# A change to a kernel

A Trainium2 kernel in raw Bass. Each change is traced through the code before it is run; then its result is given, and at the end why.

## The inputs

The reference program's inputs, by name, type and shape:

~~~text
x: float32 [2, 256, 512]
ctx_4096: float32 [2, 512, 512]
L0_attn_norm_w: float32 [512]
L0_attn_in_proj_w: float32 [18560, 512]
L0_attn_conv_w: float32 [10240, 4]
L0_attn_conv_b: float32 [10240]
L0_attn_dt_bias: float32 [128]
L0_attn_A_log: float32 [128]
L0_attn_Dp: float32 [128]
L0_attn_gnorm_w: float32 [8192]
L0_attn_out_proj_w: float32 [512, 8192]
L0_xattn_x1_scale: float32 [1]
L0_xattn_x1_zp: float32 [1]
L0_xattn_x2_scale: float32 [1]
L0_xattn_x2_zp: float32 [1]
L0_ffn_up: float32 [16, 32, 128]
L0_ffn_down: float32 [16, 128, 32]
L0_ffn_perm: int32 [512]
~~~

## The kernel

This version passes the check below. Parts that the changes do not touch are left out, as marked.

~~~python
from contextlib import ExitStack
import concourse.bass as bass
from concourse import mybir
F32 = mybir.dt.float32
F32R = mybir.dt.float32r
BF16 = mybir.dt.bfloat16
I32 = mybir.dt.int32
ALU = mybir.AluOpType
ACT = mybir.ActivationFunctionType
AX_X = mybir.AxisListType.X
P = 128
BATCH, SEQ, D = 2, 256, 512
TOK = BATCH * SEQ
TT = TOK // P
DK = D // P
GROUPS, HEADS, HD = 8, 128, 64
GH = HEADS // GROUPS
INNER = HEADS * HD
GC = INNER // GROUPS
CT = GC // P
NIN = 2 + 2 * CT
NCONV = 2 + CT
TAPS = 4
PAR = TAPS + 1
EPS = 1e-5
W_RING, RAW_RING = 6, 3
WO_RING, RAWO_RING = 4, 2
CTX = 512
FH, FD, FM = 16, 32, 128
MAGIC = 1.5 * 2.0 ** 23
def since(base, i, ring):
    return base + max(i + 1 - ring, 0)
def wait(eng, sem, value):
    if isinstance(value, int) and value <= 0:
        return
    eng.wait_ge(sem, value)
def decoder_layer(nc, x, ctx_in, w_in, w_dt, w_out, conv_par, norm_w, dt_bias, a_log, d_skip,
                  gnorm, quant, up, down, perm, perm_by_part, out):
    acs_dram = nc.dram_tensor("acs_parts", [3, HEADS, TOK], BF16, kind="Internal").ap()
    with ExitStack() as ctx:
        def sb(name, shape, dt=F32):
            return ctx.enter_context(nc.sbuf_tensor(name, shape, dt))
        def psum(name, shape):
            return ctx.enter_context(nc.psum_tensor(name, shape, F32))
        def sem(name):
            return ctx.enter_context(nc.semaphore(name))
        res = sb("res", [P, TT, D])
# ... lines 48 to 87 left out
        half = sb("half", [P, 2, TT])
        stats = sb("stats", [P, TT, 6])
        mv = sb("mv", [P, TT, 2])
        rstd = sb("rstd", [P, TT])
# ... lines 92 to 94 left out
        qs = sb("qs", [P, 4])
        qd = sb("qd", [P, 8])
        qa = sb("qa", [P, TT])
        qb = sb("qb", [P, TT])
        rowq = sb("rowq", [P, TT])
# ... lines 100 to 179 left out
        s_uph = sem("up_hi_done")
        s_upl = sem("up_lo_done")
        s_cq = sem("q2_sums_ready")
        s_ev = sem("variance_ready")
        s_ep = sem("rstd_ready")
        s_aff = sem("quant_scales")
        s_x1 = sem("norm_scaled")
        s_q1 = sem("norm_quantised")
# ... lines 188 to 191 left out
        s_rq = sem("row_terms_ready")
        s_pr = sem("product_ready")
        s_px = sem("row_terms_added")
# ... lines 195 to 221 left out
        e1 = hdt[:, 2:4, :].rearrange("p a (b n) -> p (a b) n", b=2)
        q1 = eA[:, 0, :, :].rearrange("p a n -> p (a n)").bitcast(BF16).rearrange("p (t d) -> p t d", t=TT)
# ... lines 224 to 227 left out
        up_raw = rawo[:, 0, :].rearrange("p (a m) -> p a m", a=DK)
        up_hi, up_lo = (a[:, :, :].rearrange("p k (j m) -> p k j m", j=4) for a in (wo_hi, wo_lo))
# ... lines 230 to 235 left out
        def out_bank(t):
            return ps_in[:, t - 2, :] if t >= 2 else ps_o[:, t, :]
        def feature_bank(k):
            return (ps_df[:, 0, :], ps_df[:, 1, :], ps_y[:, :], ps_t[:, :])[k]
        def permuted_bank(k):
            return (ps_in if k < 2 else ps_o)[:, k % 2, :]
        def df_bank(m, t, k):
            if isinstance(m, int) and m == last_m and t:
                return (ps_df[:, 0, :], ps_df[:, 1, :], ps_t[:, :])[k]
            return ps_df[:, (3 * t + k) % 2, :]
        def wide_bank(i):
            return permuted_bank(i % 4)
        def turned_bank(k):
            return (ps_df if k < 2 else ps_o)[:, k % 2, :]
        def first_tiles(n):
            if isinstance(n, int) and n < 2:
                return range(W_RING) if n == 0 else range(0)
            return range(4)
        def step_tiles(n, t):
            if isinstance(n, int) and n == 0:
                return range(W_RING + 2 * t, W_RING + 2 * t + 2)
            return range(4 + 2 * t, min(4 + 2 * t + 2, NIN))
        def out_tile_at(t):
            return {0: 2, 1: 3, 3: 4, 4: 5, 5: 6, 6: 7}.get(t)
        def diagonal(bank, k):
            return bank.rearrange("p (b i) -> p b i", b=BATCH)[:, :, 0:P] if k < 2 else bank
        def bank_in(n, i):
            if isinstance(n, int) and n == 0 and i % 4 >= 2:
                return ps_o[:, i % 2, :]
            return ps_in[:, i % 2, :]
        loops = GROUPS
        last_m = GROUPS - 1
        block = ctx.enter_context(nc.Block())
        @block.sync
        def _(sp):
            for t in range(TT):
                sp.dma_start(res[:, t, :], x[t * P:(t + 1) * P, :]).then_inc(s_x[t], 16)
            loads = [(nw[:, :], norm_w), (hcol[:, 0:1], dt_bias), (hcol[:, 1:2], a_log), (d2[:, :], d_skip),
                     (gn_in[:, :], gnorm), (convp[:, :, :], conv_par),
# ... lines 275 to 280 left out
            def rows(g):
                for q in range(4):
                    src = acs_dram[:, bass.ds(g * GH + 4 * q, 4), :]
                    sp.dma_start(mov[32 * q:32 * q + 3, :, :], src).then_inc(s_rows, 16)
                    sp.dma_start(sta[32 * q + 3:32 * q + 6, :, :], src).then_inc(s_rows, 16)
            def load_in(n, i):
                wait(sp, s_lo, since(NIN * n, i, RAW_RING))
                sp.dma_start(raw[:, i % RAW_RING, :], w_in[bass.ds(n, 1), i, :, :]
                             .rearrange("a p c -> (a p) c")).then_inc(s_raw[i % RAW_RING], 16)
            def load_out(m, q):
                wait(sp, s_olo, since(CT * m, q, RAWO_RING))
                sp.dma_start(rawo[:, q % RAWO_RING, :], w_out[bass.ds(m, 1), q, :, :]
                             .rearrange("a p c -> (a p) c")).then_inc(s_rawo[q % RAWO_RING], 16)
# ... lines 294 to 321 left out
            def load_context(blocks):
                for c in blocks:
                    sp.dma_start(ctx_raw[c], ctx_in[c // DK, (c % DK) * P:(c % DK + 1) * P, :])\
                      .then_inc(s_ctx[c], 16)
            sp.wait_ge(s_lo, NIN * GROUPS)
            load_context((0, 1, 2))
            load_out(last_m, 0)
            load_out(last_m, 1)
            sp.wait_ge(s_conv, NCONV * GROUPS)
            sp.wait_ge(s_gate, CT * GROUPS)
# ... lines 332 to 334 left out
            for q in range(2, CT):
                load_out(last_m, q)
            sp.wait_ge(s_olo, CT * GROUPS)
            sp.dma_start(up_raw, up).then_inc(s_ffw, 16)
            sp.dma_start(down_sb, down).then_inc(s_ffw, 16)
            for t in range(TT):
                sp.wait_ge(s_store, t + 1)
                sp.dma_start(out[t * P:(t + 1) * P, :], res[:, t, :]).then_inc(s_out, 16)
            sp.wait_ge(s_out, 16 * TT)
        @block.gpsimd
        def _(pool):
            pool.memset(ident[:, :], 0.0).then_inc(s_pp, 1)
            pool.memset(half[:, :, :], -0.5).then_inc(s_pp, 1)
            pool.memset(keep[:, :], 0.25).then_inc(s_pp, 1)
            pool.memset(sel[:, :], 1.0).then_inc(s_pp, 1)
# ... lines 350 to 365 left out
            pool.wait_ge(s_var, 2)
            pool.tensor_tensor(rstds[:, :, :], rstds[:, :, :], half[:, :, :], ALU.pow).then_inc(s_rst, 1)
            def split_in(n, i):
                pool.wait_ge(s_hi, NIN * n + i + 1)
                wait(pool, s_in, since(NIN * n, i, W_RING))
                pool.tensor_tensor(w_lo[:, i % W_RING, :], raw[:, i % RAW_RING, :],
                                   w_hi[:, i % W_RING, :].bitcast(F32), ALU.subtract).then_inc(s_lo, 1)
            def split_out(m, q):
                pool.wait_ge(s_ohi, CT * m + q + 1)
                wait(pool, s_ou, since(CT * m, q, WO_RING))
                pool.tensor_tensor(wo_lo[:, q % WO_RING, :], rawo[:, q % RAWO_RING, :],
                                   wo_hi[:, q % WO_RING, :].bitcast(F32), ALU.subtract).then_inc(s_olo, 1)
            def decays_b(m, t):
                pool.wait_ge(s_exp, 3 * CT * m + 3 * t + 3)
                if t == 0:
                    pool.wait_ge(s_tf, (CT + 2) * (m + 1))
                b = eB[:, t % 2, :, :]
                pool.tensor_tensor(b, b, gmB[:, :, :].rearrange("p b i -> p (b i)").unsqueeze(1)
                                   .broadcast_to([P, 2, BATCH * P]), ALU.mult).then_inc(s_mb, 1)
            def add_square(m, t):
                pool.wait_ge(s_sq, CT * m + t + 1)
                if t > 1:
                    pool.wait_ge(s_sqs, (CT - 1) * m + t - 1)
                pool.tensor_tensor(sqsum[:, :], sqsum[:, :], sq[:, :], ALU.add).then_inc(s_sqs, 1)
            def group_rms(m):
                pool.wait_ge(s_ms, m + 1)
                pool.tensor_tensor(rgrp[:, :], ssum[:, :], half[:, 0, :], ALU.pow).then_inc(s_r, 1)
            def iteration(n, do_in, do_ssd):
                m = n - 1
                if do_in:
                    for i in first_tiles(n):
                        split_in(n, i)
                        if not do_ssd and i == 0:
                            pool.wait_ge(s_pa, 2)
                            pool.tensor_tensor(wo_lo[:, dt_slot, :], wdt_raw, wo_hi[:, dt_slot, :].bitcast(F32),
                                               ALU.subtract).then_inc(s_dtw, 1)
                for t in range(CT):
                    if do_ssd and t + 1 < CT:
# ... lines 404 to 407 left out
                    if not do_ssd and t >= CT - TT:
                        k = t - (CT - TT)
                        pool.wait_ge(s_u, k + 1)
                        pool.tensor_tensor(res[:, k, :], res[:, k, :], u[:, k, :], ALU.add)\
                            .then_inc(s_res, 1)
                    if do_ssd:
                        if t:
                            add_square(m, t)
                        if t >= 4:
                            split_out(m, t - 4)
                if do_ssd:
                    split_out(m, 4)
                    split_out(m, 5)
                    group_rms(m)
                    split_out(m, 6)
                    split_out(m, 7)
                if do_in:
                    decays_b(n, 0)
            iteration(0, True, False)
            iteration(1, True, True)
            with pool.Fori(2, loops) as n:
                iteration(n, True, True)
            for q in range(2):
                split_out(last_m, q)
            for t in range(CT):
                if t + 1 < CT:
                    decays_b(last_m, t + 1)
                if t:
                    add_square(last_m, t)
                if out_tile_at(t):
                    split_out(last_m, out_tile_at(t))
            group_rms(last_m)
            for k in range(2):
                if k == 1:
                    for j in range(4):
                        r = slice(FD * j, FD * (j + 1))
                        pool.wait_ge(s_uph, j + 1)
                        pool.tensor_tensor(up_lo[r, :, j, :], up_raw[r, :, :], up_hi[r, :, j, :].bitcast(F32),
                                           ALU.subtract).then_inc(s_upl, 1)
                    pool.wait_ge(s_upl, 4)
                pool.wait_ge(s_ev, k + 1)
                pool.tensor_tensor(rstd[:, :], rstd[:, :], half[:, 0, :], ALU.pow).then_inc(s_ep, 1)
        @block.scalar
        def _(act):
            def cast_in(n, i):
                act.wait_ge(s_raw[i % RAW_RING], (NIN // RAW_RING * 16) * n + 16 * (i // RAW_RING + 1))
                wait(act, s_in, since(NIN * n, i, W_RING))
                act.activation(w_hi[:, i % W_RING, :], raw[:, i % RAW_RING, :], ACT.Copy).then_inc(s_hi, 1)
            def cast_out(m, q):
                act.wait_ge(s_rawo[q % RAWO_RING], (CT // RAWO_RING * 16) * m + 16 * (q // RAWO_RING + 1))
                wait(act, s_ou, since(CT * m, q, WO_RING))
                act.activation(wo_hi[:, q % WO_RING, :], rawo[:, q % RAWO_RING, :], ACT.Copy).then_inc(s_ohi, 1)
            def conv_dst(c):
                return bc[:, c, :] if c < 2 else hid[:, c - 2, :]
            def tap0(n, c, do_ssd):
                i = c if c < 2 else 2 * c - 1
                act.wait_ge(s_in, NIN * n + i + 1)
                if c == 0:
                    act.wait_ge(s_cur, 2 * n + 1)
                if c < 2:
                    wait(act, s_t, (CT + 2) * n)
                elif do_ssd:
                    act.wait_ge(s_z1, CT * (n - 1) + c - 1)
                act.activation(conv_dst(c), bank_in(n, i), ACT.Identity, scale=curc[:, c * PAR + 3:c * PAR + 4],
                               bias=curc[:, c * PAR + 4:c * PAR + 5]).then_inc(s_tap0, 1)
            def conv_tanh(n, c):
                act.wait_ge(s_taps, NCONV * n + c + 1)
                wait(act, s_conv, since(NCONV * n, c, 2))
                act.activation(th[:, c % 2, :], conv_dst(c), ACT.Tanh, scale=0.5).then_inc(s_cth, 1)
            def gate_tanh(n, t):
                act.wait_ge(s_in, NIN * n + 3 + 2 * t)
                wait(act, s_gate, CT * n + t)
                act.activation(gth[:, :], bank_in(n, 2 + 2 * t), ACT.Tanh, scale=0.5).then_inc(s_gth, 1)
# ... lines 481 to 493 left out
            def z_high_and_square(m, t):
                act.wait_ge(s_z, CT * m + t + 1)
                wait(act, s_ou, CT * m)
                act.activation(z_hi[:, t, :], z[:, t % 2, :], ACT.Copy,
                               scale=curs[:, CT + t:CT + t + 1]).then_inc(s_zhi, 1)
                if t == 0:
                    wait(act, s_ss, m)
                else:
                    wait(act, s_sqs, (CT - 1) * m + t - 1)
                act.activation(sqsum[:, :] if t == 0 else sq[:, :], z[:, t % 2, :],
                               ACT.Square).then_inc(s_sq, 1)
# ... lines 505 to 554 left out
            def dt_exp():
                act.wait_ge(s_dtv, 1)
                act.activation(sp_e, sp_a, ACT.Exp, scale=-1.0).then_inc(s_dta, 1)
            def dt_log():
                act.wait_ge(s_dtv, 2)
                act.activation(sp_l, sp_w, ACT.Ln).then_inc(s_dta, 1)
                act.preload_act_table(ACT.Exp)
                act.wait_ge(s_dta, 2)
                act.activation(sp_r, sp_l, ACT.Exp, scale=-1.0).then_inc(s_dta, 1)
            act.wait_ge(s_par, 16 * 7)
            act.activation(hcol[:, 2:3], hcol[:, 1:2], ACT.Exp).then_inc(s_pa, 1)
            cast_in(0, 0)
            act.wait_ge(s_nT, TT)
            for k in range(DK):
                act.activation(h_hi[:, k, :], turned_bank(k), ACT.Copy, scale=nw[:, k:k + 1]).then_inc(s_nhi, 1)
            act.wait_ge(s_wdt, 16)
            act.activation(wo_hi[:, dt_slot, :], wdt_raw, ACT.Copy).then_inc(s_pa, 1)
            cast_in(0, 1)
            iteration(0, True, False)
            iteration(1, True, True)
            with act.Fori(2, loops) as n:
                iteration(n, True, True)
            cast_out(last_m, 0)
            cast_out(last_m, 1)
            for t in range(CT):
                if t + 1 < CT:
                    exps(last_m, t + 1, (0, 1, 2))
                z_high_and_square(last_m, t)
                if out_tile_at(t):
                    cast_out(last_m, out_tile_at(t))
                act.wait_ge(s_ctx[t], 16)
                act.activation(ctx_raw[t], ctx_raw[t], ACT.Identity, scale=qd[:, 1:2], bias=qs[:, 3:4])\
                   .then_inc(s_cs, 1)
            act.preload_act_table(ACT.Gelu)
            act.wait_ge(s_aff, 1)
            for t in range(TT):
                act.activation(e1[:, t, :], res[:, t, :], ACT.Identity, scale=qa[:, t:t + 1],
                               bias=qb[:, t:t + 1]).then_inc(s_x1, 1)
            act.wait_ge(s_q1t, 1)
            act.activation(q1T[:, 0:2, :].rearrange("p a n -> p (a n)"), ps_y[:, :].bitcast(BF16), ACT.Copy)\
               .then_inc(s_q1a, 1)
            act.wait_ge(s_ffw, 32)
            act.wait_ge(s_ou, CT * GROUPS)
            for w in (wo_hi, wo_lo):
                act.activation(w[:, :, :].rearrange("p a n -> p (a n)"), ones[:, :].broadcast_to([P, WO_RING * D]),
                               ACT.Copy, scale=0.0).then_inc(s_upz, 1)
            act.wait_ge(s_upz, 2)
            for j in range(4):
                r = slice(FD * j, FD * (j + 1))
                act.activation(up_hi[r, :, j, :], up_raw[r, :, :], ACT.Copy).then_inc(s_uph, 1)
            act.wait_ge(s_rq, 1)
            for t in range(TT):
                act.activation(res[:, t, :], res[:, t, :], ACT.Identity, bias=rowq[:, t:t + 1]).then_inc(s_px, 1)
            act.wait_ge(s_ft, 1)
            for k in range(DK):
                act.activation(f_hi[:, k, :], feature_bank(k), ACT.Copy).then_inc(s_fhi, 1)
            for k in range(DK):
                act.wait_ge(s_p, k + 1)
                act.activation(p_hi[:, k, :], permuted_bank(k), ACT.Copy).then_inc(s_phi, 1)
            for h in range(FH):
                act.wait_ge(s_up, h + 1)
                act.activation(gel[h], wide_bank(h), ACT.Gelu).then_inc(s_gl, 1)
        @block.vector
        def _(dve):
            chain = [0]
            def step(ins):
                chain[0] += 1
                ins.then_inc(s_v, 1)
                dve.wait_ge(s_v, chain[0])
            for t in range(TT):
                dve.wait_ge(s_x[t], 16)
                dve.bn_stats(stats[:, t, :], res[:, t, :]).then_inc(s_v, 1)
            for t in range(TT):
                dve.wait_ge(s_v, t + 1)
                dve.bn_aggr(mv[:, t, :], stats[:, t, :]).then_inc(s_v, 1)
            chain[0] = 2 * TT
            dve.wait_ge(s_v, 2 * TT)
            dve.tensor_scalar(rstds[:, 0, :], mv[:, :, 1], EPS, None, ALU.add).then_inc(s_var, 1)
            dve.wait_ge(s_var, 1)
            dve.scalar_tensor_tensor(rstds[:, 1, :], rstds[:, 0, :], EPS, mv[:, :, 1], ALU.mult, ALU.add)\
               .then_inc(s_var, 1)
            dve.wait_ge(s_rst, 1)
            for t in range(TT):
                dve.tensor_scalar(v[:, t, :], res[:, t, :], mv[:, t, 0:1], rstds[:, 1, t:t + 1],
                                  ALU.subtract, ALU.mult).then_inc(s_nt, 1)
            dve.memset(ones[:, :], 1.0)
            dve.memset(ones_b[:, :], 1.0)
# ... lines 642 to 644 left out
            for t in range(TT):
                dve.tensor_scalar(u[:, t, :], res[:, t, :], mv[:, t, 0:1], rstds[:, 0, t:t + 1],
                                  ALU.subtract, ALU.mult).then_inc(s_u, 1)
            dve.wait_ge(s_par, 16 * 7)
            for k in range(DK):
                dve.wait_ge(s_nhi, k + 1)
                dve.scalar_tensor_tensor(h_lo[:, k, :], turned_bank(k), nw[:, k:k + 1],
                                         h_hi[:, k, :].bitcast(F32), ALU.mult, ALU.subtract).then_inc(s_nlo, 1)
            dve.tensor_scalar(skipgn[:, :, CT:2 * CT], gn_in[:, :].rearrange("p (g t) -> p g t", g=GROUPS),
                              0.5, None, ALU.mult)
            dve.wait_ge(s_perm, 32)
            dve.tensor_copy(perm_row[:, :], perm_row_i)
            dve.tensor_copy(perm_col[:, :], perm_col_i[:, :])
            for k in range(2):
                dve.reciprocal(qd[:, k:k + 1], qs[:, 2 * k:2 * k + 1])
                dve.tensor_scalar(qd[:, 2 + k:3 + k], qs[:, 2 * k + 1:2 * k + 2], -128.0, None, ALU.add)
            step(dve.tensor_tensor(qd[:, 4:5], qs[:, 0:1], qs[:, 2:3], ALU.mult))
            dve.scalar_tensor_tensor(qd[:, 5:6], qd[:, 2:3], -1.0, qd[:, 4:5], ALU.mult, ALU.mult)
            dve.tensor_scalar(qd[:, 6:7], qd[:, 2:3], float(D), None, ALU.mult)
            step(dve.scalar_tensor_tensor(qd[:, 7:8], qd[:, 3:4], -1.0, qd[:, 4:5], ALU.mult, ALU.mult))
            def dt_abs():
                dve.wait_ge(s_dt, 1)
                step(dve.tensor_scalar(sp_v, ps_y[:, :], hcol[:, 0:1], None, ALU.add))
                dve.scalar_tensor_tensor(sp_a, sp_v, -1.0, sp_v, ALU.mult, ALU.max).then_inc(s_dtv, 1)
            def dt_w():
                dve.wait_ge(s_dta, 1)
                dve.tensor_scalar(sp_w, sp_e, 1.0, None, ALU.add).then_inc(s_dtv, 1)
                dve.wait_ge(s_dtv, 2)
                step(dve.tensor_scalar(sp_a, sp_w, -1.0, None, ALU.add))
                step(dve.tensor_tensor(sp_c, sp_e, sp_a, ALU.subtract))
            def dt_sum():
                dve.wait_ge(s_dta, 3)
                step(dve.tensor_tensor(sp_c, sp_c, sp_r, ALU.mult))
                step(dve.tensor_tensor(sp_c, sp_c, sp_l, ALU.add))
                dve.scalar_tensor_tensor(dt_h, sp_v, 0.0, sp_c, ALU.max, ALU.add).then_inc(s_dtv, 1)
                dve.wait_ge(s_dtv, 3)
                step(dve.tensor_scalar(r1, dt_h, hcol[:, 2:3], -1.0, ALU.mult, ALU.mult))
            def dt_keep():
                dve.wait_ge(s_dtt, 1)
                dve.tensor_scalar(dtT[:, :, :], ps_y[:, :].rearrange("p (c h) -> p c h", c=TT), 0.5, None,
                                  ALU.mult).then_inc(s_dtT, 1)
                dve.wait_ge(s_dtT, 1)
                dve.tensor_copy(dtg[:, :, :], dtT[:, :, 0:GH]).then_inc(s_cur, 1)
                dve.wait_ge(s_cur, 2)
            def running_sums():
                for b in range(BATCH):
                    seq = slice(b * SEQ, (b + 1) * SEQ)
                    step(dve.tensor_tensor_scan(acs[:, seq], one_row[:, seq], r1[:, seq], 0.0, ALU.mult, ALU.add))
                step(dve.tensor_copy(parts[:, 0, :], acs))
            def other_parts():
                step(dve.tensor_tensor(r1, acs, parts[:, 0, :], ALU.subtract))
                step(dve.tensor_copy(parts[:, 1, :], r1))
                step(dve.tensor_tensor(r2, r1, parts[:, 1, :], ALU.subtract))
                dve.tensor_copy(parts[:, 2, :], r2).then_inc(s_dtv, 1)
            def skip_params():
                dve.wait_ge(s_skip, 1)
                step(dve.tensor_scalar(skipgn[:, :, 0:CT], ps_df[:, 0, 0:GROUPS * CT]
                                       .rearrange("p (g t) -> p g t", g=GROUPS), 0.5, None, ALU.mult))
            def conv_dst(c):
                return bc[:, c, :] if c < 2 else hid[:, c - 2, :]
            def taps(n, c):
# ... lines 706 to 709 left out
                for a in range(1, TAPS):
                    last = dve.scalar_tensor_tensor(y[:, :, a:], src[:, :, 0:SEQ - a],
                                                    curc[:, c * PAR + 3 - a:c * PAR + 4 - a], y[:, :, a:],
                                                    ALU.mult, ALU.add)
                    if a < TAPS - 1:
                        last.then_inc(s_vt, 1)
                        dve.wait_ge(s_vt, (TAPS - 2) * (NCONV * n + c) + a)
                last.then_inc(s_taps, 1)
            def conv_silu(n, c):
                dve.wait_ge(s_cth, NCONV * n + c + 1)
                dve.scalar_tensor_tensor(conv_dst(c), th[:, c % 2, :], 1.0, conv_dst(c), ALU.add, ALU.mult)\
                   .then_inc(s_conv, 1)
            def gated(n, t):
                dve.wait_ge(s_gth, CT * n + t + 1)
                if isinstance(n, int) and n == 0 and t == 6:
                    dve.wait_ge(s_acs, 16)
                dve.scalar_tensor_tensor(gate[:, t, :], gth[:, :], 1.0, bank_in(n, 2 + 2 * t), ALU.add, ALU.mult)\
                   .then_inc(s_gate, 1)
            def turned(n, t):
                dve.wait_ge(s_t, (CT + 2) * n + t + 1)
                dve.tensor_tensor(
                    hdt[:, :, t * P:(t + 1) * P].rearrange("p c (h q) -> p c h q", h=2),
                    ps_t[:, :].rearrange("p (c h q) -> p c h q", c=TT, h=2),
                    dtg[:, :, 2 * t:2 * t + 2].unsqueeze(3).broadcast_to([P, TT, 2, HD]),
                    ALU.mult).then_inc(s_tf, 1)
            def scores(n):
                dve.wait_ge(s_t, (CT + 2) * n + CT + 1)
                src = ps_t[:, :].rearrange("p (b i) -> p b i", b=BATCH)
                dve.tensor_tensor(gmA[:, :, 0:P], src[:, :, 0:P], keep[:, :].unsqueeze(1).broadcast_to([P, BATCH, P]),
                                  ALU.mult)
                dve.tensor_scalar(gmA[:, :, P:SEQ], src[:, :, P:SEQ], 0.25, None, ALU.mult).then_inc(s_tf, 1)
                dve.wait_ge(s_t, (CT + 2) * n + CT + 2)
                dve.tensor_tensor(gmB[:, :, :], ps_t[:, 0:BATCH * P].rearrange("p (b i) -> p b i", b=BATCH),
                                  keep[:, :].unsqueeze(1).broadcast_to([P, BATCH, P]), ALU.mult).then_inc(s_tf, 1)
            def decays_a(m, t):
                dve.wait_ge(s_exp, 3 * CT * m + 3 * t + 2)
                if t == 0:
                    dve.wait_ge(s_tf, (CT + 2) * (m + 1))
                a = eA[:, t % 2, :, :]
                dve.tensor_tensor(a, a, gmA[:, :, :].rearrange("p b i -> p (b i)").unsqueeze(1)
                                  .broadcast_to([P, 2, TOK]), ALU.mult).then_inc(s_ma, 1)
            def ssd_params(m):
                wait(dve, s_zhi, CT * m)
                dve.tensor_copy(curs[:, :], skipgn[:, bass.ds(m, 1), :].rearrange("p a c -> p (a c)"))\
                   .then_inc(s_curs, 1)
            def skip_and_gate(m, t):
                dve.wait_ge(s_y, CT * m + t + 1)
                wait(dve, s_sq, since(CT * m, t, 2))
                dve.scalar_tensor_tensor(z[:, t % 2, :], hid[:, t, :], curs[:, t:t + 1], ps_y[:, :],
                                         ALU.mult, ALU.add).then_inc(s_z1, 1)
                dve.wait_ge(s_z1, CT * m + t + 1)
                dve.tensor_tensor(z[:, t % 2, :], z[:, t % 2, :], gate[:, t, :], ALU.mult).then_inc(s_z, 1)
            def z_low(m, t):
                dve.wait_ge(s_zhi, CT * m + t + 1)
                wait(dve, s_ou, CT * m)
                dve.scalar_tensor_tensor(z_lo[:, t, :], z[:, t % 2, :], curs[:, CT + t:CT + t + 1],
                                         z_hi[:, t, :].bitcast(F32), ALU.mult, ALU.subtract).then_inc(s_zlo, 1)
            def mean_square(m):
                dve.wait_ge(s_ss, m + 1)
                dve.tensor_scalar(ssum[:, :], ps_y[:, 0:TT], 1.0 / (4 * GC), EPS, ALU.mult, ALU.add)\
                   .then_inc(s_ms, 1)
            def add_output(t):
                dve.scalar_tensor_tensor(res[:, t, :], out_bank(t), rgrp[:, t:t + 1], res[:, t, :],
                                         ALU.mult, ALU.add).then_inc(s_ofi if t >= 2 else s_of, 1)
            def iteration(n, do_in, do_ssd):
                m = n - 1
# ... lines 776 to 832 left out
                    for t in (2, 3, 0, 1):
                        if t == 0:
                            dve.wait_ge(s_ou, CT * (m + 1))
                        add_output(t)
            iteration(0, True, False)
            iteration(1, True, True)
            with dve.Fori(2, loops) as n:
                iteration(n, True, True)
            def round_context(c):
                dve.wait_ge(s_cs, c + 1)
                step(dve.tensor_scalar(ctx_raw[c], ctx_raw[c], 0.0, 255.0, ALU.max, ALU.min))
                dve.tensor_scalar(q2[:, c, :], ctx_raw[c], MAGIC, -(MAGIC + 128.0), ALU.add, ALU.add)\
                   .then_inc(s_q2, 1)
            def one_hot(k):
                dve.tensor_scalar(take[:, k, :], perm_row[:, :], dcol[:, k:k + 1], None, ALU.is_equal)\
                   .then_inc(s_tp, 1)
                dve.tensor_scalar(put[:, k, :], iota_row[:, :], perm_col[:, k:k + 1], None, ALU.is_equal)\
                   .then_inc(s_tp, 1)
            ssd_params(last_m)
            dve.wait_ge(s_curs, GROUPS)
            dve.wait_ge(s_iota, 2)
            for t in range(CT):
                skip_and_gate(last_m, t)
                if t + 1 < CT:
                    decays_a(last_m, t + 1)
                z_low(last_m, t)
                round_context(t)
                if t < DK:
                    one_hot(t)
            mean_square(last_m)
            def variance_of_all():
                dve.wait_ge(s_v, chain[0])
                for t in range(TT):
                    dve.bn_aggr(mv[:, t, :], stats[:, t, :]).then_inc(s_v, 1)
                chain[0] += TT
                dve.wait_ge(s_v, chain[0])
                dve.tensor_scalar(rstd[:, :], mv[:, :, 1], EPS, None, ALU.add).then_inc(s_ev, 1)
            def statistics(t):
                dve.bn_stats(stats[:, t, :], res[:, t, :]).then_inc(s_v, 1)
                chain[0] += 1
            dve.wait_ge(s_r, GROUPS)
            for pair, ready in (((2, 3), (s_oin, GROUPS)), ((0, 1), (s_ou, CT * GROUPS))):
                dve.wait_ge(*ready)
                for t in pair:
                    add_output(t)
                dve.wait_ge(s_ofi if 2 in pair else s_of, 2 * GROUPS)
                for t in pair:
                    statistics(t)
            variance_of_all()
            dve.wait_ge(s_ep, 1)
            step(dve.tensor_scalar(qa[:, :], rstd[:, :], qd[:, 0:1], None, ALU.mult))
            step(dve.tensor_tensor(qb[:, :], mv[:, :, 0], qa[:, :], ALU.mult))
            dve.tensor_scalar(qb[:, :], qb[:, :], -1.0, qs[:, 1:2], ALU.mult, ALU.add).then_inc(s_aff, 1)
            for t in range(TT):
                dve.wait_ge(s_x1, t + 1)
                step(dve.tensor_scalar(e1[:, t, :], e1[:, t, :], 0.0, 255.0, ALU.max, ALU.min))
                dve.tensor_scalar(q1[:, t, :], e1[:, t, :], MAGIC, -(MAGIC + 128.0), ALU.add, ALU.add)\
                   .then_inc(s_q1, 1)
            dve.wait_ge(s_cq, 1)
            for t in range(2):
                step(dve.scalar_tensor_tensor(res[:, t, :], ps_df[:, t // 2, :], qd[:, 5:6], res[:, t, :],
                                              ALU.mult, ALU.add))
            dve.wait_ge(s_q1t, 1)
            dve.tensor_copy(q1T[:, 2:4, :].rearrange("p a n -> p (a n)"), ps_t[:, :].bitcast(BF16)).then_inc(s_q1v, 1)
            for t in range(2, TT):
                step(dve.scalar_tensor_tensor(res[:, t, :], ps_df[:, t // 2, :], qd[:, 5:6], res[:, t, :],
                                              ALU.mult, ALU.add))
            dve.wait_ge(s_rs, 1)
            dve.tensor_scalar(rowq[:, :], ps_y[:, 0:TT], qd[:, 6:7], qd[:, 7:8], ALU.subtract, ALU.mult)\
               .then_inc(s_rq, 1)
            for t in range(TT):
                dve.wait_ge(s_px, t + 1)
                dve.wait_ge(s_pr, t + 1)
                step(dve.scalar_tensor_tensor(res[:, t, :], out_bank(t), qd[:, 4:5], res[:, t, :],
                                              ALU.mult, ALU.add))
                statistics(t)
            variance_of_all()
            dve.wait_ge(s_ep, 2)
            for t in range(TT):
                dve.tensor_scalar(e1[:, t, :], res[:, t, :], mv[:, t, 0:1], rstd[:, t:t + 1],
                                  ALU.subtract, ALU.mult).then_inc(s_f, 1)
            for k in range(DK):
                dve.wait_ge(s_fhi, k + 1)
                dve.tensor_tensor(f_lo[:, k, :], feature_bank(k), f_hi[:, k, :].bitcast(F32), ALU.subtract)\
                   .then_inc(s_flo, 1)
            for k in range(DK):
                dve.wait_ge(s_phi, k + 1)
                dve.tensor_tensor(p_lo[:, k, :], permuted_bank(k), p_hi[:, k, :].bitcast(F32), ALU.subtract)\
                   .then_inc(s_plo, 1)
            for k in range(DK):
                dve.wait_ge(s_dn, k + 1)
                src = feature_bank(k)
                step(dve.tensor_copy(f_hi[:, k, :], src))
                dve.tensor_tensor(f_lo[:, k, :], src, f_hi[:, k, :].bitcast(F32), ALU.subtract).then_inc(s_dlo, 1)
            for t in range(TT):
                dve.wait_ge(s_fin, t + 1)
                dve.tensor_tensor(res[:, t, :], res[:, t, :], wide_bank(t), ALU.add).then_inc(s_store, 1)
        @block.tensor
        def _(pe):
            def split3(dst, lhs, rhs, first, last):
                (lh, ll), (rh, rl) = lhs, rhs
                pe.matmul(dst, lh, rh, start=first, stop=False)
                pe.matmul(dst, lh, rl, start=False, stop=False)
                return pe.matmul(dst, ll, rh, start=False, stop=last)
            pe.wait_ge(s_pp, 5)
            for t in range(TT):
                pe.wait_ge(s_nt, t + 1)
                for k in range(DK):
                    last = pe.transpose(turned_bank(k)[:, t * P:(t + 1) * P], v[:, t, k * P:(k + 1) * P],
                                        ident[:, :])
                last.then_inc(s_nT, 1)
            def dt_product():
                pe.wait_ge(s_dtw, 1)
                for k in range(DK):
                    cols = slice(k * P, (k + 1) * P)
                    last = split3(ps_y[:, :], (wo_hi[:, dt_slot, cols], wo_lo[:, dt_slot, cols]),
                                  (h_hi[:, k, :], h_lo[:, k, :]), k == 0, k == DK - 1)
                last.then_inc(s_dt, 1)
                pe.wait_ge(s_par, 16 * 7)
                pe.matmul(ps_df[:, 0, 0:GROUPS * CT], sel[:, :], d2[:, :], start=True, stop=True).then_inc(s_skip, 1)
            def dt_turn():
                pe.wait_ge(s_dtv, 3)
                for t in range(TT):
                    last = pe.transpose(ps_y[:, t * P:(t + 1) * P], dt_h[:, t * P:(t + 1) * P], ident[:, :])
                last.then_inc(s_dtt, 1)
            def project(n, i, do_ssd):
# ... lines 959 to 971 left out
                for k in range(DK):
                    if not do_ssd and i == 0:
                        pe.wait_ge(s_nlo, k + 1)
                    cols = slice(k * P, (k + 1) * P)
                    last = split3(bank_in(n, i), (w_hi[:, i % W_RING, cols], w_lo[:, i % W_RING, cols]),
                                  (h_hi[:, k, :], h_lo[:, k, :]), k == 0, k == DK - 1)
                last.then_inc(s_in, 1)
            def turn(n, t):
                pe.wait_ge(s_conv, NCONV * n + t + 3)
                wait(pe, s_tf, (CT + 2) * n + t)
                for c in range(TT):
                    last = pe.transpose(ps_t[:, c * P:(c + 1) * P], hid[:, t, c * P:(c + 1) * P], ident[:, :])
                last.then_inc(s_t, 1)
            def scores_a(n):
                pe.wait_ge(s_tf, (CT + 2) * n + CT)
                for b in range(BATCH):
                    at = b * SEQ
                    last = pe.matmul(ps_t[:, at:at + SEQ], bc[:, 0, at:at + P], bc[:, 1, at:at + SEQ],
                                     start=True, stop=True)
                last.then_inc(s_t, 1)
            def scores_b(n):
                pe.wait_ge(s_tf, (CT + 2) * n + CT + 1)
                for b in range(BATCH):
                    at = b * SEQ + P
                    last = pe.matmul(ps_t[:, b * P:(b + 1) * P], bc[:, 0, at:at + P], bc[:, 1, at:at + P],
                                     start=True, stop=True)
                last.then_inc(s_t, 1)
            def diffs(m, t, banks):
                if t == 0:
                    pe.wait_ge(s_rows, 16 * 8 * (m + 1))
                for k in banks:
                    if isinstance(m, int) and m == last_m and t:
                        pe.wait_ge(s_exp, 3 * CT * m + (3 if t == 1 else 3 * (t - 1) + k + 1))
                    else:
# ... lines 1006 to 1008 left out
                    for hh in heads:
                        h = 2 * t + hh
                        q = slice(32 * (h // 4), 32 * (h // 4) + 6)
                        for b in range(BATCH):
                            at = b * SEQ if k < 2 else b * SEQ + P
# ... lines 1014 to 1018 left out
            def outputs(m, t):
# ... lines 1020 to 1024 left out
                for b in range(BATCH):
                    at = b * SEQ
                    for half_seq in range(2):
                        for hh in range(2):
                            rows_ = slice(HD * hh, HD * (hh + 1))
                            w = hdt[:, 2 * b + half_seq, t * P + HD * hh:t * P + HD * (hh + 1)]
                            if half_seq == 0:
# ... lines 1032 to 1037 left out
                last.then_inc(s_y, 1)
            def token_sums(m):
                pe.wait_ge(s_sqs, (CT - 1) * (m + 1))
                pe.wait_ge(s_z1, CT * (m + 1))
                for t in range(TT):
                    last = pe.matmul(ps_y[:, t:t + 1], sqsum[:, t * P:(t + 1) * P], ones[:, :],
                                     start=True, stop=True)
                last.then_inc(s_ss, 1)
            def out_pair(m, j, token_tiles, do_in):
# ... lines 1047 to 1055 left out
                for k in (2 * j, 2 * j + 1):
                    for t in token_tiles:
                        cols = slice(t * P, (t + 1) * P)
                        last = split3(out_bank(t), (z_hi[:, k, cols], z_lo[:, k, cols]),
                                      (wo_hi[:, k % WO_RING, :], wo_lo[:, k % WO_RING, :]), k == 0, k == CT - 1)
# ... lines 1061 to 1064 left out
            def iteration(n, do_in, do_ssd):
# ... lines 1066 to 1095 left out
                if do_ssd:
                    out_pair(m, 0, (2, 3), do_in)
                    token_sums(m)
                    out_pair(m, 1, (2, 3), do_in)
                scores_a(n)
                diffs(n, 0, (0, 1))
                if do_ssd:
                    out_pair(m, 2, (0, 1), do_in)
                    out_pair(m, 2, (2, 3), do_in)
                scores_b(n)
                diffs(n, 0, (2,))
                if do_ssd:
                    out_pair(m, 3, (2, 3), do_in)
                    out_pair(m, 3, (0, 1), do_in)
            iteration(0, True, False)
            iteration(1, True, True)
            with pe.Fori(2, loops) as n:
                iteration(n, True, True)
            pe.wait_ge(s_tf, (CT + 2) * GROUPS)
            def out_tile(k):
                if k == 0:
                    pe.wait_ge(s_of, 2 * last_m)
                pe.wait_ge(s_zlo, CT * last_m + k + 1)
                pe.wait_ge(s_olo, CT * last_m + k + 1)
                for t in (0, 1, 2, 3) if k < CT - 1 else (2, 3, 0, 1):
                    cols = slice(t * P, (t + 1) * P)
                    last = split3(out_bank(t), (z_hi[:, k, cols], z_lo[:, k, cols]),
                                  (wo_hi[:, k % WO_RING, :], wo_lo[:, k % WO_RING, :]), k == 0, k == CT - 1)
                    if k == CT - 1 and t == 3:
                        last.then_inc(s_oin, 1)
                        token_sums(last_m)
                last.then_inc(s_ou, 1)
            for t in range(CT):
                if t + 1 < CT:
                    diffs(last_m, t + 1, (0, 1, 2))
                outputs(last_m, t)
                if t >= 2:
                    out_tile(t - 2)
            out_tile(CT - 2)
            out_tile(CT - 1)
            pe.wait_ge(s_q2, BATCH * DK)
            pe.wait_ge(s_exp, 3 * CT * GROUPS)
            for b in range(BATCH):
                for k in range(DK):
                    last = pe.matmul(ps_df[:, b, :], ones_b[:, :], q2[:, b * DK + k, :],
                                     start=(k == 0), stop=(k == DK - 1))
            last.then_inc(s_cq, 1)
            pe.wait_ge(s_ms, GROUPS)
            pe.wait_ge(s_tf, (CT + 2) * GROUPS)
            for t in range(TT):
                pe.wait_ge(s_q1, t + 1)
                for k in range(DK):
                    bank = (ps_t if k >= 2 else ps_y)[:, :].bitcast(BF16)
                    at = (k % 2) * TOK + t * P
                    last = pe.transpose(bank[:, at:at + P], q1[:, t, k * P:(k + 1) * P], ident_b[:, :])
            last.then_inc(s_q1t, 1)
            def product(t, ks):
                for k in ks:
                    last = pe.matmul(out_bank(t), q1T[:, k, t * P:(t + 1) * P], q2[:, (t // 2) * DK + k, :],
                                     start=(k == 0), stop=(k == DK - 1), skip_group_check=True)
                return last
            pe.wait_ge(s_q1a, 1)
            pe.wait_ge(s_of, 2 * GROUPS)
            pe.wait_ge(s_ofi, 2 * GROUPS)
            for t in range(TT):
                product(t, (0, 1))
            pe.wait_ge(s_q1v, 1)
            for t in range(TT):
                for k in range(DK):
                    last = pe.matmul(ps_y[:, t:t + 1], q1T[:, k, t * P:(t + 1) * P], ones_b[:, 0:1],
                                     start=(k == 0), stop=(k == DK - 1))
            last.then_inc(s_rs, 1)
            for t in range(TT):
                product(t, (2, 3)).then_inc(s_pr, 1)
            for t in range(TT):
                pe.wait_ge(s_f, t + 1)
                for k in range(DK):
                    last = pe.transpose(feature_bank(k)[:, t * P:(t + 1) * P], e1[:, t, k * P:(k + 1) * P],
                                        ident[:, :])
            last.then_inc(s_ft, 1)
            pe.wait_ge(s_tp, 2 * DK)
# ... lines 1177 to 1185 left out
            def up_product(h):
                if h < 4:
                    pe.wait_ge(s_plo, h + 1)
                else:
                    pe.wait_ge(s_gl, h - 3)
                if h >= 4 and h % 4 == 0:
                    pe.wait_ge(s_plo, h // 4 + 1)
                k, j = h // 4, h % 4
                split3(wide_bank(h), (up_hi[:, k, j, :], up_lo[:, k, j, :]), (p_hi[:, k, :], p_lo[:, k, :]),
                       True, True).then_inc(s_up, 1)
            def down_product(k):
                pe.wait_ge(s_gl, 4 * k + 4)
                for h in range(4 * k, 4 * k + 4):
                    last = pe.matmul(feature_bank(k)[FD * (h % 4):FD * (h % 4) + FD, :], down_sb[:, h, :],
                                     gel[h], start=True, stop=True, skip_group_check=True)
                last.then_inc(s_dn, 1)
            def put_back(k, t):
                pe.wait_ge(s_dlo, k + 1)
                for part in (f_hi, f_lo):
                    last = pe.matmul(wide_bank(t), part[:, k, t * P:(t + 1) * P], put[:, k, :],
                                     start=(k == 0 and part is f_hi), stop=(k == DK - 1 and part is f_lo),
                                     skip_group_check=True)
                if k == DK - 1:
                    last.then_inc(s_fin, 1)
            pe.wait_ge(s_upl, 4)
            for h in range(FH):
                up_product(h)
# ... lines 1213 to 1217 left out
_INS = ["x", "ctx", "w_in", "w_dt", "w_out", "conv_par", "norm_w", "dt_bias", "a_log", "d_skip", "gnorm",
        "quant", "up", "down", "perm", "perm_by_part"]
def lay_out(np, i):
    w = np.asarray(i["L0_attn_in_proj_w"])
    bcn = GROUPS * P
    def tiles(rows):
        r = rows.reshape(-1, P, DK, P)
        return r.transpose(0, 3, 2, 1)
    gate_t = tiles(w[:INNER]).reshape(GROUPS, CT, P, DK, P)
    hid_t = tiles(w[INNER:2 * INNER]).reshape(GROUPS, CT, P, DK, P)
    b_t = tiles(w[2 * INNER:2 * INNER + bcn]).reshape(GROUPS, 1, P, DK, P)
    c_t = tiles(w[2 * INNER + bcn:2 * INNER + 2 * bcn]).reshape(GROUPS, 1, P, DK, P)
    by_turns = np.stack([gate_t, hid_t], axis=2).reshape(GROUPS, 2 * CT, P, DK, P)
    w_in = np.concatenate([b_t, c_t, by_turns], axis=1).reshape(GROUPS, NIN, P, DK * P)
    w_dt = tiles(w[2 * INNER + 2 * bcn:]).reshape(P, DK * P)
    w_out = np.asarray(i["L0_attn_out_proj_w"]).T.reshape(GROUPS, CT, P, D)
    par = np.concatenate([np.asarray(i["L0_attn_conv_w"]), np.asarray(i["L0_attn_conv_b"])[:, None]], axis=1)
    hp = par[:INNER].reshape(GROUPS, CT, P, PAR)
    bp = par[INNER:INNER + bcn].reshape(GROUPS, 1, P, PAR)
# ... lines 1237 to 1254 left out
def kernel(**inputs):
# ... lines 1256 to 1261 left out
    for name in _INS:
        a = np.ascontiguousarray(laid[name])
        arrays[f"in_{name}"] = a
        args.append(nc.dram_tensor(f"in_{name}", a.shape, mybir.dt.from_np(a.dtype), kind="ExternalInput").ap())
    args.append(nc.dram_tensor("out_x", (TOK, D), F32, kind="ExternalOutput").ap())
# ... lines 1267 to 1270 left out
~~~

## The check

Each version is built for the chip and then run in the instruction-level simulator with its race detector on. The run must end, and the outputs must be finite and agree with the reference within bounds. A version can fail by a data race, a semaphore race, a deadlock, NaN or inf, wrong values, a read of memory that it has not written, or a refusal by the build. The simulator fills memory that was never written with NaN and refuses most reads of bytes that still belong to an earlier tile.

## Change 1, to the kernel above

~~~diff
--- before.py
+++ after.py
@@ -437,16 +437,15 @@
                 if out_tile_at(t):
                     split_out(last_m, out_tile_at(t))
             group_rms(last_m)
-            for k in range(2):
-                if k == 1:
-                    for j in range(4):
-                        r = slice(FD * j, FD * (j + 1))
-                        pool.wait_ge(s_uph, j + 1)
-                        pool.tensor_tensor(up_lo[r, :, j, :], up_raw[r, :, :], up_hi[r, :, j, :].bitcast(F32),
-                                           ALU.subtract).then_inc(s_upl, 1)
-                    pool.wait_ge(s_upl, 4)
+            for k, tiles in enumerate((slice(2, 4), slice(0, 2), slice(0, 2), slice(2, 4))):
                 pool.wait_ge(s_ev, k + 1)
-                pool.tensor_tensor(rstd[:, :], rstd[:, :], half[:, 0, :], ALU.pow).then_inc(s_ep, 1)
+                pool.tensor_tensor(rstd[:, tiles], rstd[:, tiles], half[:, 0, tiles], ALU.pow).then_inc(s_ep, 1)
+            pool.wait_ge(s_ep, 4)
+            for j in range(4):
+                r = slice(FD * j, FD * (j + 1))
+                pool.wait_ge(s_uph, j + 1)
+                pool.tensor_tensor(up_lo[r, :, j, :], up_raw[r, :, :], up_hi[r, :, j, :].bitcast(F32),
+                                   ALU.subtract).then_inc(s_upl, 1)
         @block.scalar
         def _(act):
             def cast_in(n, i):
@@ -586,13 +585,16 @@
                 act.activation(ctx_raw[t], ctx_raw[t], ACT.Identity, scale=qd[:, 1:2], bias=qs[:, 3:4])\
                    .then_inc(s_cs, 1)
             act.preload_act_table(ACT.Gelu)
-            act.wait_ge(s_aff, 1)
-            for t in range(TT):
+            for k, t in enumerate((2, 3, 0, 1)):
+                act.wait_ge(s_aff, k // 2 + 1)
                 act.activation(e1[:, t, :], res[:, t, :], ACT.Identity, scale=qa[:, t:t + 1],
                                bias=qb[:, t:t + 1]).then_inc(s_x1, 1)
             act.wait_ge(s_q1t, 1)
             act.activation(q1T[:, 0:2, :].rearrange("p a n -> p (a n)"), ps_y[:, :].bitcast(BF16), ACT.Copy)\
                .then_inc(s_q1a, 1)
+            act.wait_ge(s_rq, 1)
+            for t in range(TT):
+                act.activation(res[:, t, :], res[:, t, :], ACT.Identity, bias=rowq[:, t:t + 1]).then_inc(s_px, 1)
             act.wait_ge(s_ffw, 32)
             act.wait_ge(s_ou, CT * GROUPS)
             for w in (wo_hi, wo_lo):
@@ -602,9 +604,6 @@
             for j in range(4):
                 r = slice(FD * j, FD * (j + 1))
                 act.activation(up_hi[r, :, j, :], up_raw[r, :, :], ACT.Copy).then_inc(s_uph, 1)
-            act.wait_ge(s_rq, 1)
-            for t in range(TT):
-                act.activation(res[:, t, :], res[:, t, :], ACT.Identity, bias=rowq[:, t:t + 1]).then_inc(s_px, 1)
             act.wait_ge(s_ft, 1)
             for k in range(DK):
                 act.activation(f_hi[:, k, :], feature_bank(k), ACT.Copy).then_inc(s_fhi, 1)
@@ -860,16 +859,27 @@
                 if t < DK:
                     one_hot(t)
             mean_square(last_m)
-            def variance_of_all():
+            def variance(tiles):
                 dve.wait_ge(s_v, chain[0])
-                for t in range(TT):
+                for t in tiles:
                     dve.bn_aggr(mv[:, t, :], stats[:, t, :]).then_inc(s_v, 1)
-                chain[0] += TT
+                chain[0] += 2
                 dve.wait_ge(s_v, chain[0])
-                dve.tensor_scalar(rstd[:, :], mv[:, :, 1], EPS, None, ALU.add).then_inc(s_ev, 1)
+                two = slice(tiles[0], tiles[0] + 2)
+                dve.tensor_scalar(rstd[:, two], mv[:, two, 1], EPS, None, ALU.add).then_inc(s_ev, 1)
             def statistics(t):
                 dve.bn_stats(stats[:, t, :], res[:, t, :]).then_inc(s_v, 1)
                 chain[0] += 1
+            def quant_scales(tiles):
+                two = slice(tiles[0], tiles[0] + 2)
+                step(dve.tensor_scalar(qa[:, two], rstd[:, two], qd[:, 0:1], None, ALU.mult))
+                step(dve.tensor_tensor(qb[:, two], mv[:, two, 0], qa[:, two], ALU.mult))
+                dve.tensor_scalar(qb[:, two], qb[:, two], -1.0, qs[:, 1:2], ALU.mult, ALU.add).then_inc(s_aff, 1)
+            def round_norm(t, done):
+                dve.wait_ge(s_x1, done + 1)
+                step(dve.tensor_scalar(e1[:, t, :], e1[:, t, :], 0.0, 255.0, ALU.max, ALU.min))
+                dve.tensor_scalar(q1[:, t, :], e1[:, t, :], MAGIC, -(MAGIC + 128.0), ALU.add, ALU.add)\
+                   .then_inc(s_q1, 1)
             dve.wait_ge(s_r, GROUPS)
             for pair, ready in (((2, 3), (s_oin, GROUPS)), ((0, 1), (s_ou, CT * GROUPS))):
                 dve.wait_ge(*ready)
@@ -878,16 +888,16 @@
                 dve.wait_ge(s_ofi if 2 in pair else s_of, 2 * GROUPS)
                 for t in pair:
                     statistics(t)
-            variance_of_all()
-            dve.wait_ge(s_ep, 1)
-            step(dve.tensor_scalar(qa[:, :], rstd[:, :], qd[:, 0:1], None, ALU.mult))
-            step(dve.tensor_tensor(qb[:, :], mv[:, :, 0], qa[:, :], ALU.mult))
-            dve.tensor_scalar(qb[:, :], qb[:, :], -1.0, qs[:, 1:2], ALU.mult, ALU.add).then_inc(s_aff, 1)
-            for t in range(TT):
-                dve.wait_ge(s_x1, t + 1)
-                step(dve.tensor_scalar(e1[:, t, :], e1[:, t, :], 0.0, 255.0, ALU.max, ALU.min))
-                dve.tensor_scalar(q1[:, t, :], e1[:, t, :], MAGIC, -(MAGIC + 128.0), ALU.add, ALU.add)\
-                   .then_inc(s_q1, 1)
+                variance(pair)
+                if 2 in pair:
+                    dve.wait_ge(s_ep, 1)
+                    quant_scales(pair)
+            round_norm(2, 0)
+            round_norm(3, 1)
+            dve.wait_ge(s_ep, 2)
+            quant_scales((0, 1))
+            round_norm(0, 2)
+            round_norm(1, 3)
             dve.wait_ge(s_cq, 1)
             for t in range(2):
                 step(dve.scalar_tensor_tensor(res[:, t, :], ps_df[:, t // 2, :], qd[:, 5:6], res[:, t, :],
@@ -906,9 +916,10 @@
                 step(dve.scalar_tensor_tensor(res[:, t, :], out_bank(t), qd[:, 4:5], res[:, t, :],
                                               ALU.mult, ALU.add))
                 statistics(t)
-            variance_of_all()
-            dve.wait_ge(s_ep, 2)
-            for t in range(TT):
+                if t % 2:
+                    variance((t - 1, t))
+            for t in range(TT):
+                dve.wait_ge(s_ep, 3 + t // 2)
                 dve.tensor_scalar(e1[:, t, :], res[:, t, :], mv[:, t, 0:1], rstd[:, t:t + 1],
                                   ALU.subtract, ALU.mult).then_inc(s_f, 1)
             for k in range(DK):
@@ -1123,7 +1134,6 @@
                                   (wo_hi[:, k % WO_RING, :], wo_lo[:, k % WO_RING, :]), k == 0, k == CT - 1)
                     if k == CT - 1 and t == 3:
                         last.then_inc(s_oin, 1)
-                        token_sums(last_m)
                 last.then_inc(s_ou, 1)
             for t in range(CT):
                 if t + 1 < CT:
@@ -1132,6 +1142,7 @@
                 if t >= 2:
                     out_tile(t - 2)
             out_tile(CT - 2)
+            token_sums(last_m)
             out_tile(CT - 1)
             pe.wait_ge(s_q2, BATCH * DK)
             pe.wait_ge(s_exp, 3 * CT * GROUPS)
@@ -1142,8 +1153,8 @@
             last.then_inc(s_cq, 1)
             pe.wait_ge(s_ms, GROUPS)
             pe.wait_ge(s_tf, (CT + 2) * GROUPS)
-            for t in range(TT):
-                pe.wait_ge(s_q1, t + 1)
+            for done, t in enumerate((2, 3, 0, 1)):
+                pe.wait_ge(s_q1, done + 1)
                 for k in range(DK):
                     bank = (ps_t if k >= 2 else ps_y)[:, :].bitcast(BF16)
                     at = (k % 2) * TOK + t * P
~~~

### Trace

1. The diff, hunk by hunk.
 - Pool: two full-width pows on `rstd` become four half-width ones, over columns 2:4, 0:2, 0:2, 2:4. They wait on `s_ev` 1..4 and raise `s_ep` to 4. The `up_lo` split moves after them behind `wait_ge(s_ep, 4)`, and `wait_ge(s_upl, 4)` goes.
 - Scalar: `e1` is written in order 2, 3, 0, 1 under `s_aff` 1, 1, 2, 2. The `rowq` additions (`s_px`) move ahead of the `up` weight work.
 - Vector: `variance_of_all` becomes `variance(tiles)`. `quant_scales` and `round_norm` run in pairs, touching `mv`, `rstd`, `qa`, `qb`, `e1`, `q1`, `s_v`, `s_aff` and `s_q1`. The final `e1` loop waits on `s_ep` 3 or 4.
 - Tensor: `token_sums(last_m)` moves from inside `out_tile(7)` to before it, and the `q1` transposes run 2, 3, 0, 1.

2. `s_ev` against `s_ep`.
 - Vector calls `variance((2,3))` for `s_ev`=1 and `variance((0,1))` for 2. In the product loop `if t % 2` gives `variance((0,1))` at t=1 for 3 and `variance((2,3))` at t=3 for 4.
 - Pool's slices for k=0..3 are 2:4, 0:2, 0:2, 2:4, the same columns in the same order.
 - Final loop: `3 + t // 2` is 3, 3, 4, 4 for t=0..3, matching the halves. The pairing is right.

3. Can a pow and a Vector access meet on `rstd`?
 - The first write of 0:2 may follow at once after pow 0 on 2:4, but Vector has already passed `wait_ge(s_ep, 1)`.
 - The second write of 0:2 (`s_ev`=3) comes after `wait_ge(s_ep, 2)` and after the `step` that read `rstd[:, 0:2]`.
 - The write of 2:4 (`s_ev`=4) may overlap pow 2, which touches 0:2 only, so the bytes are disjoint.
 - `s_ep` 3 and 4 both come from Pool. Each of its cores starts the next instruction as soon as it finishes its share, and an instruction completes when all eight cores are done (the Trainium skill's GPSIMD Engine Reference). The same core also takes its share of pow 2 before pow 3, so count 3 means pow 2. Consecutive pows share no bytes across cores.

4. The `s_v` count. Two `statistics` add 2, and `variance` waits on `chain[0]`, issues two `bn_aggr`, adds 2 and waits again.
 - With C before the loop: C+2, C+4 after the first variance, C+6 after the two steps of `quant_scales((2,3))`, C+8 after statistics 0 and 1, and C+10 after the variance.
 - Each `.then_inc(s_v, 1)` has one addition to `chain`, and all come from Vector. In the product loop t=0 gives step+1 and stats+1, t=1 the same, then +2. The count closes.

5. Same-engine reads after writes.
 - `variance` waits for both `bn_aggr` before its `tensor_scalar` reads `mv[:, two, 1]`.
 - `quant_scales` puts a `step` after `qa` and after the first `qb`. The last `qb` write is read only by Scalar, behind `s_aff`.
 - `mv[:, 0:2]` is rewritten at the second variance; its old readers were fenced by `s_ep` 2 and the step.
 - `stats[:, t]` is rewritten only long after its `bn_aggr` had been waited for.

6. The ping-pong between Scalar and Vector.
 - `s_aff`=1 is raised inside the pair loop, and Scalar writes `e1[:, 2]` and `e1[:, 3]` (`s_x1` 1, 2).
 - `round_norm(2, 0)` waits for 1, and `round_norm(3, 1)` for 2.
 - Then `s_ep` 2, `quant_scales((0, 1))`, `s_aff`=2, and Scalar writes tiles 0 and 1 (`s_x1` 3, 4) for `round_norm(0, 2)` and `(1, 3)`. There is no cycle, and the count names the right tile each time.

7. `e1` aliases `hdt[:, 2:4, :]`. Scalar now writes it after `s_oin` rather than after the final `s_ou`. Can `outputs(last_m, ...)` still be reading `hdt`?
 - `e1[:, 2:4]` is `hdt[:, 3, :]`. The last `outputs(last_m, 7)` is issued before `out_tile(6)` and `out_tile(7)`.
 - The `s_oin` increment is attached to a matmul of `out_tile(7)`, and MATMULs start and complete in program order (the Trainium skill, TensorE: Matmul & The Clock Gate). All those reads are over when `s_oin` reaches `GROUPS`. The remaining `out_tile(7)` matmuls read `z_hi`, `z_lo`, `wo_hi` and `wo_lo`.

8. `q1` aliases `eA[:, 0]`. All `round_norm` calls stand after the pair loop, whose second trip waited for `s_ou` = 64, so no `outputs` read of `eA` remains.

9. `res` while Scalar reads tiles 2 and 3 early.
 - `add_output(0)` and `add_output(1)` write tiles 0 and 1 only. Tiles 2 and 3 were fenced by `s_ofi` = 16 before `statistics`, hence before `s_aff`.
 - Next writes to `res` follow `wait_ge(s_x1, 4)` in `round_norm(1, 3)`.
 - `qa[:, 0:2]` and `qb[:, 0:2]` are written while Scalar may read columns 2 and 3, so the bytes are disjoint.

10. `token_sums(last_m)` earlier. It waits for `s_sqs` = 56 and `s_z1` = 64. Does either need `out_tile(7)`?
 - `s_z1` 64 needs `s_y` 64 from `outputs(7)`, already issued.
 - `s_sqs` 56 needs `add_square(7)`. Pool first does `split_out(last_m, 7)`, needing `s_ou` ≥ `since(56, 7, 4)` = 60, which is `out_tile(3)`, issued at t=5. Scalar's `cast_out` 7 needs the same 60. No cycle.
 - It writes `ps_y`, whose last Vector reader is `skip_and_gate(7)`, covered by `s_z1`. The open groups lie in `ps_in` and `ps_o`, separate from `ps_y`, so their written-bits are not cleared.
 - `mean_square` reads `ps_y`, and the next PE write there waits for `s_ms` = `GROUPS`.

11. The transposes: tile t goes to `at = (k % 2) * 512 + t * 128`, with `done + 1` = 1..4 against rounding order 2, 3, 0, 1. That matches. A 2-byte transpose overwrites, and clearing bits leaves the other tiles' data, so order does not matter. `s_q1t` follows the last.

12. The moved `s_px` block.
 - Scalar waits for `s_rq`. It needs `s_rs`, which needs `s_q1a` (issued just before by Scalar), `s_q1v` and the products; none needs `s_uph` or `s_upl`.
 - Pool's `wait_ge(s_ep, 4)` needs `s_ev` 4, hence `s_px` 4 and `s_pr` 4, all obtainable before `s_uph`. Had `s_px` stayed behind the casts it would still not wait on Pool's `wait_ge(s_ep, 4)`. PE waits for `s_upl` 4 only before `up_product`, after the `s_f` transposes. No loop.

13. The removed `wait_ge(s_upl, 4)` guarded nothing shared with the pow. `up_lo` aliases `wo_lo`, zeroed by Scalar before `s_upz` 2 and `s_uph`, and each split still waits for `s_uph` j+1. Its reader, PE, keeps its own wait.

14. Final `e1` overwrite: the old readers finished, since Vector passed `s_q1t`, which required `s_q1` 4. Feature transposes reuse `ps_y`, `ps_t` and `ps_df` after `s_f`, behind all Vector reads of them; Scalar's `ps_y` read is covered by `s_q1a`. The product banks are not feature banks. No new operand has a new memory or dtype, and the column slices are plain two-wide views.

15. Weighing. Left-out lines cover `iteration`, `outputs`, `diffs` and some aliases, but the moved accesses rest on printed waits. The riskiest new access is Scalar's early write of `e1[:, 2]` over `hdt`. It closes on `last.then_inc(s_oin, 1)` in `out_tile(7)`, after every `outputs`. No fault was found, so the forecast is a pass.

Verdict before the run: it passes the check (chance of passing: 91 in 100).

### Result

The version passed the check.

## Why change 1 passed

A near version failed with a data race:

~~~text
RaceCondition: Serialization hazard (Pool instruction with Q7 core 2 reading SBUF partitions 32-47 then Pool instruction with Q7 core 0 reading SBUF partitions 32-47): the earlier instruction is Pool instruction #363 and engine Pool is only synchronized with Pool instructions through #361 when the current instruction issues; two Q7 cores both reading, or both writing, the same 16 SBUF partitions at the same time can corrupt data and hang the Pool engine (seen on trn2 hardware). Make the Pool engine wait for the earlier instruction's completion before it issues the current one.
Earlier instruction:
[cut]
~~~

From that version to this one:

~~~diff
--- before.py
+++ after.py
@@ -441,4 +441,5 @@
                 pool.wait_ge(s_ev, k + 1)
                 pool.tensor_tensor(rstd[:, tiles], rstd[:, tiles], half[:, 0, tiles], ALU.pow).then_inc(s_ep, 1)
+            pool.wait_ge(s_ep, 4)
             for j in range(4):
                 r = slice(FD * j, FD * (j + 1))
@@ -1134,5 +1135,4 @@
                     if k == CT - 1 and t == 3:
                         last.then_inc(s_oin, 1)
-                        token_sums(last_m)
                 last.then_inc(s_ou, 1)
             for t in range(CT):
@@ -1143,4 +1143,5 @@
                     out_tile(t - 2)
             out_tile(CT - 2)
+            token_sums(last_m)
             out_tile(CT - 1)
             pe.wait_ge(s_q2, BATCH * DK)
~~~

The delicate place is Pool's move from the pows to the `up_lo` split. Each pow starts at partition 0 and spans all partitions, so core 2 serves 32-47. The split for `j = 1` uses `r = slice(32, 64)`, so core 0 serves 32-47. The message gives the deciding rule: two Q7 cores reading, or both writing, the same 16 partitions need a completion wait between the instructions. The Trainium skill's GPSIMD Engine Reference says only that consecutive Pool instructions are no barrier between cores, and warns of stale reads.

`pool.wait_ge(s_ep, 4)` supplies that wait. Without it, `s_uph` proves only `s_ep` 2: Scalar raises it after `s_rq`, and Vector raises `s_rq` after `dve.wait_ge(s_ep, 2)`. That fits "only synchronized with Pool instructions through #361". So #361 is likely the second pow and #363 the fourth, with the `j = 1` split the current instruction; the message prints neither line.

In the kernel before the change, the first pow was covered through `s_ep` 1, `s_aff` and Scalar's later `s_uph`, and `pool.wait_ge(s_upl, 4)` stood between the splits and the second pow. Now no pow follows the splits. The simulator's pass settles nothing about the chip; a chip run is not run.

The trace in hindsight. The forecast was right, but no step tested the hazard the near version hit. Steps 2, 4, 7 and 10 closed the counts, the `hdt` alias and the cycle question soundly. Step 13 is false: "guarded nothing shared with the pow". In the old order that wait kept splits starting at partitions 32, 64 and 96 apart from a pow starting at 0, whose cores serve the same partitions differently; the bytes differ, the partitions do not. Step 12 weighed `wait_ge(s_ep, 4)` only as a possible deadlock, never as the line that orders the cores. Among Pool instructions, step 3 compared pow with pow only. Steps 7 and 8 leaned on `outputs`, partly left out, and step 15 said so. The pass shows no fault the checker detects in those accesses on the simulated run.

To carry over. When Pool instructions are reordered or a Pool wait is removed, compare the start partitions of each Pool operand with those of every earlier Pool instruction not yet known complete, reads with reads and writes with writes: if they differ and the ranges overlap, find a wait or an explicit drain that proves the earlier instruction complete, even when they share no bytes.
